# First full version of the fused pre-norm graph-attention kernel in raw engine blocks: split-precision projections, scores, masked softmax and weighted values over 128 graphs

A Trainium2 kernel in raw Bass, reviewed for correctness before it was run.

## The reference

~~~python
import numpy as np
import jax
import jax.numpy as jnp
def _softmax(x, axis=-1):
    return jax.nn.softmax(x, axis=axis)
def _gelu(x):
    return jax.nn.gelu(x, approximate=True)
def _silu(x):
    return jax.nn.silu(x)
def _sigmoid(x):
    return jax.nn.sigmoid(x)
def _layernorm(x, axis=-1, eps=1e-05):
    m = jnp.mean(x, axis=axis, keepdims=True)
    v = jnp.var(x, axis=axis, keepdims=True)
    return (x - m) / jnp.sqrt(v + eps)
def _scatter_add(tgt, idx, src, axis=0):
    return tgt.at[idx].add(src)
def _segment_sum(src, seg, n):
    return jax.ops.segment_sum(src, seg, n)
kernel_name = 'mk_adj_preln_d1_adj_r2_c952da'
def setup_inputs(seed: int=0):
    np.random.seed(seed)
    _w = jnp.asarray
    def _rec_inputs():
        import jax
        import jax.numpy as jnp
        _gk = jax.random.key(seed)
        x = -0.0001538 + 1 * jax.random.normal(jax.random.fold_in(_gk, 1), (128, 128, 384), jnp.float32)
        _a = jax.random.bernoulli(jax.random.fold_in(_gk, 2), 0.03125, (128, 128, 128))
        _a = jnp.logical_or(_a, jnp.swapaxes(_a, -1, -2))
        _a = jnp.logical_or(_a, jnp.eye(128, dtype=bool))
        _af = _a.astype(jnp.float32)
        _af = _af * jax.random.uniform(jax.random.fold_in(_gk, 3), (128, 128, 128), jnp.float32, 0.05, 0.999992)
        adj = _af
        return (x, adj)
    x, adj = _rec_inputs()
    def _L0_gnn_setup():
        import jax, jax.numpy as jnp
        import numpy as np
        B, N, D, H = (8, 512, 384, 12)
        HD = D // H
        def _split_heads(x):
            b, n, _ = x.shape
            return x.reshape(b, n, H, HD).transpose(0, 2, 1, 3)
        key = jax.random.key(seed)
        ks = jax.random.split(key, 10)
        input_graph = jax.random.normal(ks[0], (B, N, D), dtype=jnp.float32)
        u = jax.random.uniform(ks[1], (B, N, N), dtype=jnp.float32)
        keep = jax.random.uniform(ks[2], (B, N, N)) < 0.15
        adj = jnp.where(keep, u, 0.0)
        s = 1.0 / np.sqrt(D)
        Wq = jax.random.normal(ks[3], (D, D), dtype=jnp.float32) * s
        bq = jnp.zeros((D,), dtype=jnp.float32)
        Wk = jax.random.normal(ks[4], (D, D), dtype=jnp.float32) * s
        bk = jnp.zeros((D,), dtype=jnp.float32)
        Wv = jax.random.normal(ks[5], (D, D), dtype=jnp.float32) * s
        bv = jnp.zeros((D,), dtype=jnp.float32)
        beta = jnp.asarray(0.1, dtype=jnp.float32)
        return {'input_graph': input_graph, 'adj': adj, 'Wq': Wq, 'bq': bq, 'Wk': Wk, 'bk': bk, 'Wv': Wv, 'bv': bv, 'beta': beta}
    _L0_gnn_all = _L0_gnn_setup()
    _L0_gnn_in = {k: v for k, v in _L0_gnn_all.items() if k in ('Wq', 'bq', 'Wk', 'bk', 'Wv', 'bv', 'beta')}
    del _L0_gnn_all
    return {'x': x, 'adj': adj, 'L0_gnn_Wq': _L0_gnn_in['Wq'], 'L0_gnn_bq': _L0_gnn_in['bq'], 'L0_gnn_Wk': _L0_gnn_in['Wk'], 'L0_gnn_bk': _L0_gnn_in['bk'], 'L0_gnn_Wv': _L0_gnn_in['Wv'], 'L0_gnn_bv': _L0_gnn_in['bv'], 'L0_gnn_beta': _L0_gnn_in['beta']}
def reference(x, adj, L0_gnn_Wq, L0_gnn_bq, L0_gnn_Wk, L0_gnn_bk, L0_gnn_Wv, L0_gnn_bv, L0_gnn_beta):
    import jax
    import jax.numpy as jnp
    def _L0_gnn_ref(input_graph, adj, Wq, bq, Wk, bk, Wv, bv, beta):
        import jax, jax.numpy as jnp
        import numpy as np
        B, N, D, H = (8, 512, 384, 12)
        HD = D // H
        def _split_heads(x):
            b, n, _ = x.shape
            return x.reshape(b, n, H, HD).transpose(0, 2, 1, 3)
        q = _split_heads(input_graph @ Wq + bq)
        k = _split_heads(input_graph @ Wk + bk)
        v = _split_heads(input_graph @ Wv + bv)
        scores = jnp.einsum('bhqd,bhkd->bhqk', q, k) / jnp.sqrt(jnp.asarray(HD, input_graph.dtype))
        adj_e = adj[:, None, :, :]
        scores = scores + beta * adj_e
        scores = jnp.where(adj_e > 0, scores, jnp.asarray(-9000000000000000.0, scores.dtype))
        probs = jax.nn.softmax(scores, axis=-1)
        out = jnp.einsum('bhqk,bhkd->bhqd', probs, v)
        return out.transpose(0, 2, 1, 3).reshape(input_graph.shape[0], input_graph.shape[1], D)
    h = jnp.maximum(_layernorm(x, axis=-1), 0.0)
    x = x + _L0_gnn_ref(h, adj, L0_gnn_Wq, L0_gnn_bq, L0_gnn_Wk, L0_gnn_bk, L0_gnn_Wv, L0_gnn_bv, L0_gnn_beta)
    return x
_drawn_inputs = setup_inputs
def setup_inputs(seed=0):
    import zlib
    import numpy as np
    out = dict(_drawn_inputs(seed))
    spreads = {'L0_gnn_bq': (0.0, 0.744), 'L0_gnn_bk': (0.0, 0.8), 'L0_gnn_bv': (0.0, 0.1)}
    factors = {}
    for name, (base, spread) in spreads.items():
        noise = np.random.default_rng([zlib.crc32(name.encode()), seed]).standard_normal(out[name].shape)
        drawn = base * np.exp(spread * noise) if base else spread * noise
        out[name] = jnp.asarray(drawn.astype(out[name].dtype))
    for name, factor in factors.items():
        out[name] = (out[name] * factor).astype(out[name].dtype)
    return out
~~~

## The kernel

A first version; none has passed the check yet.

The kernel computes `x + attention(relu(layernorm(x)), adj)` for 128 graphs, four graphs to a step, in a software pipeline over 32 steps with hand-written semaphores on all five engines. A prologue bounds the weight columns, rebalances Q, K and V by powers of two, splits the weights into high and low parts, and prepares the transposed activations of step 0. Each step then projects its own graphs while attention runs on the previous step's, and it normalises and transposes the next step's input. Products are kept near fp32 by adding high-high, low-high and high-low terms.

~~~python
from contextlib import ExitStack
import concourse.bass as bass
from concourse import mybir
F32 = mybir.dt.float32
F32R = mybir.dt.float32r
BF16 = mybir.dt.bfloat16
FP16 = mybir.dt.float16
I32 = mybir.dt.int32
ALU = mybir.AluOpType
ACT = mybir.ActivationFunctionType
AX = mybir.AxisListType
HEADS = 12
EPS = 1e-5
MASKED = -9000000000000000.0
EXPONENT = 0x7F800000
BINADE = 1 << 23
def graph_attention_kernel(nc, x, adj, wq, bq, wk, bk, wv, bv, beta, out):
    GRAPHS, N, D = x.shape
    P = 128
    HD = D // HEADS
    HPC = P // HD
    CH = D // P
    G = 4
    STEPS = GRAPHS // G
    TOK = G * N
    SLOTS = G * CH
    SCALE = float(HD) ** -0.5
    VW = HD + 1
    BLOCKS = {"q": (0, 1, 0), "k": (0, 0, 1)}
    STACK = 3 * HD
    assert N == P and TOK == 512 and HPC * N == 512
    UNITS = ([("q", c) for c in range(CH)] + [("k", c) for c in range(CH)]
             + [("v", 0), ("v", 1), ("turn", 0), ("v", 2), ("turn", 1), ("v", 3), ("turn", 2)])
    NB = len(UNITS)
    PROJ = [u for u in UNITS if u[0] != "turn"]
    QK = 2 * CH
    NP = len(PROJ)
    PARTS = ((0, 0), (1, 0), (0, 1))
    MMS = CH * len(PARTS)
    ATOMS = []
    for o, (kind, n) in enumerate(UNITS):
        if kind == "turn":
            ATOMS.append((o, 0, 2 * TOK))
        else:
            ATOMS += [(o, m, D if kind == "v" else TOK) for m in range(MMS)]
    TOTAL = sum(a[2] for a in ATOMS)
    PIECES = [[] for _ in range(SLOTS)]
    done = 0
    for o, m, cost in ATOMS:
        runs = PIECES[(2 * done + cost) * SLOTS // (2 * TOTAL)]
        if runs and runs[-1][0] == o:
            runs[-1] = (o, runs[-1][1], m + 1)
        else:
            runs.append((o, m, m + 1))
        done += cost
    ENDED = [[o for o, a, b in PIECES[u] if UNITS[o][0] == "turn" or b == MMS] for u in range(SLOTS)]
    x_v = x.rearrange("(s j) t d -> s t j d", j=G)
    adj_v = adj.rearrange("(s j) q k -> s q j k", j=G)
    out_v = out.rearrange("(s j) t d -> s j t d", j=G)
    with ExitStack() as ctx:
        def sb(name, shape, dt):
            return ctx.enter_context(nc.sbuf_tensor(name, shape, dt))
        def sem(name):
            return ctx.enter_context(nc.semaphore(name))
        w = sb("w", [P, 2, CH, 3 * D], F32R)
        ones = sb("ones", [P, P], BF16)
        ident = sb("ident", [P, P], F32)
        b_row = sb("b_row", [P, 2, D], F32)
        bound = sb("bound", [P, 2, D], F32)
        gap = sb("gap", [P, 2, D], I32)
        b_scaled = sb("b_scaled", [P, 2, D], F32)
        bias_qk = sb("bias_qk", [P, 2, CH], F32)
        v_bound = sb("v_bound", [P, HEADS], F32)
        v_scale = sb("v_scale", [P, HEADS], F32)
        bv_row = sb("bv_row", [P, D], F32)
        beta_col = sb("beta_col", [P, 1], F32)
        half = sb("half", [P, G], F32)
        xs = sb("xs", [P, 2, G, D], F32)
        adjs = sb("adjs", [P, G, N], F32)
        mask = sb("mask", [P, 2, G, N], F32)
        xb = sb("xb", [P, 2, G, D], F32)
        stats = sb("stats", [P, G, 6], F32)
        mean_var = sb("mean_var", [P, G, 2], F32)
        var_eps = sb("var_eps", [P, G], F32)
        neg_mean = sb("neg_mean", [P, G], F32)
        rstd = sb("rstd", [P, G], F32)
        hn = sb("hn", [P, G, D], F32)
        hT = sb("hT", [P, 2, 2, CH, TOK], F32R)
        qT = sb("qT", [P, 2, CH, TOK], FP16)
        kT = sb("kT", [P, 2, CH, TOK], FP16)
        q_st = sb("q_st", [P, 2, HPC, CH, TOK], FP16)
        k_st = sb("k_st", [P, 2, HPC, CH, TOK], FP16)
        w_raw = (k_st[:].rearrange("p a i c t -> p (a i c t)").bitcast(F32)[:, 0:CH * 3 * D]
                 .rearrange("p (c n) -> p c n", c=CH))
        w_sq = (q_st[:].rearrange("p a i c t -> p (a i c t)").bitcast(BF16)[:, 0:CH * 3 * D]
                .rearrange("p (n c d) -> p n c d", n=3, c=CH))
        v_f = sb("v_f", [P, 2, D], F32)
        v1 = sb("v1", [P, 2, G, HEADS, VW], FP16)
        v2 = sb("v2", [P, 2, G, HEADS, HD], FP16)
        biased = sb("biased", [P, 2, HPC, N], F32)
        neg_max = sb("neg_max", [P, 2, HPC], F32)
        probs = sb("probs", [P, 2, HPC, N], F32)
        pT = sb("pT", [P, 2, 2, HPC, N], FP16)
        inv_sum = sb("inv_sum", [P, 2, HEADS], F32)
        on = sb("on", [P, 2, D], F32)
        ps_s = [ctx.enter_context(nc.psum_tensor(f"ps_s{b}", [P, 512], F32)) for b in range(2)]
        ps_t = [ctx.enter_context(nc.psum_tensor(f"ps_t{b}", [P, 512], F32)) for b in range(2)]
        ps_p = [ctx.enter_context(nc.psum_tensor(f"ps_p{b}", [P, 512], F32)) for b in range(2)]
        ps_o = [ctx.enter_context(nc.psum_tensor(f"ps_o{b}", [P, 512], F32)) for b in range(2)]
        ps_n = [ps_o[0], ps_o[1], ps_t[0]]
        ps_b = [ps_s[0], ps_s[1]]
        w_in = [sem(f"w_in{n}") for n in range(3)]
        small_in = sem("small_in")
        x_in = [sem(f"x_in{b}") for b in range(2)]
        adj_in = sem("adj_in")
        q_in = sem("q_in")
        k_in = sem("k_in")
        stored = [sem(f"stored{b}") for b in range(2)]
        consts_set = sem("consts_set")
        ident_zeroed = sem("ident_zeroed")
        w_squared = sem("w_squared")
        w_summed = sem("w_summed")
        qk_scaling = sem("qk_scaling")
        v_scaling = sem("v_scaling")
        b_scaled_done = sem("b_scaled_done")
        b_turned = sem("b_turned")
        bias_set = sem("bias_set")
        wq_scaled = sem("wq_scaled")
        wk_scaled = sem("wk_scaled")
        wv_scaled = sem("wv_scaled")
        w_high = sem("w_high")
        w_low = sem("w_low")
        stats_done = sem("stats_done")
        var_done = sem("var_done")
        eps_added = sem("eps_added")
        rstd_done = sem("rstd_done")
        normed = sem("normed")
        unlinked = sem("unlinked")
        mask_done = sem("mask_done")
        xb_done = sem("xb_done")
        h_turned = sem("h_turned")
        h_high = sem("h_high")
        h_low = sem("h_low")
        proj_done = sem("proj_done")
        qk_high = sem("qk_high")
        qk_low = sem("qk_low")
        v_copied = sem("v_copied")
        v_high = sem("v_high")
        v_split = sem("v_split")
        scores_done = sem("scores_done")
        biased_done = sem("biased_done")
        exp_done = sem("exp_done")
        turned = sem("turned")
        p_high_done = sem("p_high_done")
        p_low_done = sem("p_low_done")
        pv_done = sem("pv_done")
        inverted = sem("inverted")
        scaled = sem("scaled")
        added = sem("added")
        def wait(eng, s, value):
            if not isinstance(value, int) or value > 0:
                eng.wait_ge(s, value)
        def run_steps(eng, step):
            step(0, 0)
            step(1, 1)
            with eng.Fori(1, STEPS // 2 - 1) as pair:
                step(2 * pair, 0, True)
                step(2 * pair + 1, 1, True)
            step(STEPS - 2, 0)
            step(STEPS - 1, 1)
            step(STEPS, 0)
        def has(s, looped, first, last):
            return looped or first <= s <= last
        def rows_of(row):
            return row.rearrange("(o d) -> o d", o=1).broadcast_to([P, D])
        W_COLS = [slice(n * D, (n + 1) * D) for n in range(3)]
        block = ctx.enter_context(nc.Block())
        @block.sync
        def _(sp):
            for n, src in enumerate((wq, wk, wv)):
                sp.dma_start(w_raw[:, :, W_COLS[n]], src.rearrange("(c p) n -> p c n", p=P)).then_inc(w_in[n], 16)
            for n, src in enumerate((bq, bk)):
                sp.dma_start(b_row[:, n, :], rows_of(src)).then_inc(small_in, 16)
            sp.dma_start(bv_row[:], rows_of(bv)).then_inc(small_in, 16)
            sp.dma_start(beta_col[:], beta.broadcast_to([P, 1])).then_inc(small_in, 16)
            sp.dma_start(adjs[:], adj_v[0]).then_inc(adj_in, 16)
            sp.dma_start(xs[:, 1], x_v[1]).then_inc(x_in[1], 16)
            def spread(s, par, kind):
                n, src, dst, landed = (0, qT, q_st, q_in) if kind == "q" else (1, kT, k_st, k_in)
                wait(sp, scores_done, SLOTS * (s - 1))
                wait(sp, qk_low, QK * s + CH * (n + 1))
                sp.nop(nofuse=True)
                for b, part in enumerate(BLOCKS[kind]):
                    for i in range(HPC):
                        sp.dma_start(dst[HD * b:HD * (b + 1), par, i],
                                     src[HD * i:HD * (i + 1), part]).then_inc(landed, 16)
            def store(s, j):
                wait(sp, added, G * s + j + 1)
                sp.nop(nofuse=True)
                sp.dma_start(out_v[s, j], on[:, j % 2, :]).then_inc(stored[j % 2], 16)
            def step(s, par, looped=False):
                proj, attend = has(s, looped, 0, STEPS - 1), has(s, looped, 1, STEPS)
                if has(s, looped, 2, STEPS):
                    store(s - 2, G - 1)
                if has(s, looped, 0, STEPS - 3):
                    sp.wait_ge(xb_done, G * (s + 1))
                    sp.wait_ge(normed, G * (s + 1))
                    sp.nop(nofuse=True)
                    sp.dma_start(xs[:, par], x_v[s + 2]).then_inc(x_in[par], 16)
                if proj:
                    spread(s, par, "q")
                if attend:
                    store(s - 1, 0)
                if has(s, looped, 0, STEPS - 2):
                    sp.wait_ge(mask_done, s + 1)
                    sp.nop(nofuse=True)
                    sp.dma_start(adjs[:], adj_v[s + 1]).then_inc(adj_in, 16)
                if proj:
                    spread(s, par, "k")
                if attend:
                    store(s - 1, 1)
                    store(s - 1, 2)
                if s is STEPS:
                    store(s - 1, 3)
            run_steps(sp, step)
            for b in range(2):
                sp.wait_ge(stored[b], 16 * GRAPHS // 2)
        @block.gpsimd
        def _(pool):
            pool.memset(ident[:], 0.0).then_inc(ident_zeroed, 1)
            pool.memset(ones[:], 1.0).then_inc(consts_set, 1)
            pool.wait_ge(ident_zeroed, 1)
            pool.affine_select(out=ident[:], in_=ident[:], compare_op=ALU.not_equal, fill=1.0, base=0,
                               pattern=[[-1, P]], channel_multiplier=1).then_inc(consts_set, 1)
            pool.memset(half[:], -0.5).then_inc(consts_set, 1)
            pool.wait_ge(consts_set, 3)
            def rstd_of(s):
                wait(pool, var_done, G * (s + 1))
                wait(pool, normed, G * s)
                pool.nop(nofuse=True)
                pool.tensor_scalar(var_eps[:], mean_var[:, :, 1], EPS, None, ALU.add).then_inc(eps_added, 1)
                pool.tensor_scalar(neg_mean[:], mean_var[:, :, 0], -1.0, None, ALU.mult).then_inc(eps_added, 1)
                pool.wait_ge(eps_added, 2 * (s + 1))
                pool.tensor_tensor(rstd[:], var_eps[:], half[:], ALU.pow).then_inc(rstd_done, 1)
            def normalise(s, par):
                pool.wait_ge(rstd_done, s + 1)
                wait(pool, h_turned, CH * s)
                pool.nop(nofuse=True)
                for j in range(G):
                    pool.tensor_scalar(hn[:, j, :], xs[:, par, j, :], neg_mean[:, j:j + 1], rstd[:, j:j + 1],
                                       ALU.add, ALU.mult).then_inc(normed, 1)
            def add_bias(s, par, j):
                wait(pool, x_in[par], 8 * (s - par) + 16)
                wait(pool, added, G * (s - 2) + j + 1)
                pool.tensor_tensor(xb[:, par, j, :], xs[:, par, j, :], bv_row[:], ALU.add).then_inc(xb_done, 1)
            def split_v(s, par, j):
                wait(pool, pv_done, SLOTS * (s - 2) + CH * (j + 1))
                pool.wait_ge(v_copied, G * s + j + 1)
                pool.nop(nofuse=True)
                v32 = v_f[:, j % 2].rearrange("p (h d) -> p h d", d=HD)
                pool.tensor_copy(v1[:, par, j, :, 0:HD], v32).then_inc(v_high, 1)
                pool.wait_ge(v_high, G * s + j + 1)
                pool.tensor_tensor(v2[:, par, j], v32, v1[:, par, j, :, 0:HD], ALU.subtract).then_inc(v_split, 1)
            def add_x(s, par, j):
                pool.wait_ge(scaled, G * s + j + 1)
                pool.wait_ge(xb_done, G * s + j + 1)
                pool.tensor_tensor(on[:, j % 2, :], on[:, j % 2, :], xb[:, par, j, :], ALU.add).then_inc(added, 1)
            def step(s, par, looped=False):
                proj, attend = has(s, looped, 0, STEPS - 1), has(s, looped, 1, STEPS)
                if proj:
                    add_bias(s, par, 0)
                    add_bias(s, par, 1)
                if has(s, looped, 2, STEPS):
                    add_x(s - 2, par, G - 1)
                if proj:
                    add_bias(s, par, 2)
                    add_bias(s, par, 3)
                if has(s, looped, 0, STEPS - 2):
                    rstd_of(s + 1)
                    normalise(s + 1, 1 - par)
                if attend:
                    add_x(s - 1, 1 - par, 0)
                if proj:
                    split_v(s, par, 0)
                if attend:
                    add_x(s - 1, 1 - par, 1)
                if proj:
                    split_v(s, par, 1)
                    split_v(s, par, 2)
                if attend:
                    add_x(s - 1, 1 - par, 2)
                if proj:
                    split_v(s, par, 3)
                if s is STEPS:
                    add_x(s - 1, 1 - par, 3)
            rstd_of(0)
            normalise(0, 0)
            w_c = w_raw[:, :, W_COLS[1]]
            pool.wait_ge(w_squared, 2)
            pool.wait_ge(qk_scaling, 9)
            pool.tensor_tensor(w_c, w_c, gap[:, 1:2, :].bitcast(F32).broadcast_to([P, CH, D]),
                               ALU.mult).then_inc(wk_scaled, 1)
            pool.wait_ge(w_squared, 3)
            pool.wait_ge(v_scaling, 6)
            for c in range(CH):
                w_c = w_raw[:, c, W_COLS[2]].rearrange("p (h d) -> p h d", d=HD)
                pool.tensor_tensor(w_c, w_c, v_scale[:].rearrange("p (h o) -> p h o", o=1).broadcast_to([P, HEADS, HD]),
                                   ALU.mult).then_inc(wv_scaled, 1)
            for par in range(2):
                for j in range(G):
                    pool.tensor_copy(v1[:, par, j, :, HD], v_scale[:]).then_inc(consts_set, 1)
            pool.wait_ge(small_in, 16 * 4)
            run_steps(pool, step)
        @block.tensor
        def _(pe):
            def bank_free(s, o, looped):
                if not looped and s == 0 and o < 2:
                    pe.wait_ge(h_low, o + 2)
                    return
                before, last = (s, o - 2) if o >= 2 else (s - 1, o - 2 + NB)
                kind, n = UNITS[last]
                if kind == "turn" and not looped and before == STEPS - 1:
                    return
                if kind == "turn":
                    wait(pe, h_low, CH * (before + 1) + n + 1)
                elif kind == "v":
                    wait(pe, v_copied, G * before + n + 1)
                else:
                    wait(pe, qk_low, QK * before + last + 1)
            def turn(s, bank, c):
                pe.wait_ge(normed, G * (s + 1))
                for j in range(G):
                    mm = pe.transpose(bank[:, j * N:(j + 1) * N], hn[:, j, c * P:(c + 1) * P], ident[:])
                mm.then_inc(h_turned, 1)
            def project(s, par, o, first, end, looped):
                kind, n = UNITS[o]
                bank = ps_p[(par + o) % 2]
                if first == 0:
                    bank_free(s, o, looped)
                if first == 0 and o == 0:
                    pe.wait_ge(h_low, CH * (s + 1))
                if first == 0 and n == 0 and not looped and s == 0:
                    pe.wait_ge(w_low, ("q", "k", "v").index(kind) + 1)
                for m in range(first, end):
                    c, (a, b) = m // len(PARTS), PARTS[m % len(PARTS)]
                    if kind == "v":
                        dst, stationary, moving = bank[:, 0:D], hT[:, par, a, c, n * N:(n + 1) * N], w[:, b, c, 2 * D:3 * D]
                    else:
                        col = (D if kind == "k" else 0) + n * P
                        dst, stationary, moving = bank[:], w[:, a, c, col:col + P], hT[:, par, b, c, :]
                    mm = pe.matmul(dst, stationary, moving, start=m == 0, stop=m == MMS - 1)
                if end == MMS:
                    mm.then_inc(proj_done, 1)
            def scores(s, par, u):
                j, c, n = u // CH, u % CH, SLOTS * (s - 1) + u
                if u == 0:
                    pe.wait_ge(q_in, 16 * 3 * HPC * s)
                    pe.wait_ge(k_in, 16 * 3 * HPC * s)
                wait(pe, biased_done, HPC * (n - 1))
                for i in range(HPC):
                    mm = pe.matmul(ps_s[u % 2][:, i * N:(i + 1) * N], q_st[0:STACK, 1 - par, i, c, j * N:(j + 1) * N],
                                   k_st[0:STACK, 1 - par, i, c, j * N:(j + 1) * N], start=True, stop=True)
                mm.then_inc(scores_done, 1)
            def turn_probs(n, odd):
                pe.wait_ge(exp_done, HPC * (n + 1))
                wait(pe, p_low_done, n - 1)
                for i in range(HPC):
                    mm = pe.transpose(ps_t[odd][:, i * N:(i + 1) * N], probs[:, odd, i, :], ident[:])
                mm.then_inc(turned, 1)
            def values_of(g, vp, v, n, odd):
                j, c = v // CH, v % CH
                if c == 0:
                    wait(pe, scaled, G * g + j - 1)
                    pe.wait_ge(v_split, G * g + j + 1)
                pe.wait_ge(p_low_done, n + 1)
                for i in range(HPC):
                    h = c * HPC + i
                    o = ps_o[j % 2][:, h * VW:(h + 1) * VW]
                    high, low = pT[:, odd, 0, i, :], pT[:, odd, 1, i, :]
                    first, second = v1[:, vp, j, h, :], v2[:, vp, j, h, :]
                    pe.matmul(o, high, first, start=True, stop=False)
                    pe.matmul(o, low, first, start=False, stop=False)
                    mm = pe.matmul(o[:, 0:HD], high, second, start=False, stop=True)
                mm.then_inc(pv_done, 1)
            def step(s, par, looped=False):
                proj, attend = has(s, looped, 0, STEPS - 1), has(s, looped, 1, STEPS)
                ahead = has(s, looped, 0, STEPS - 2)
                drain = 2 if not looped and s == STEPS else 0
                for u in range(SLOTS + drain):
                    n = SLOTS * (s - 1) + u
                    if attend and u < SLOTS:
                        scores(s, par, u)
                    if attend and u - 1 < SLOTS and (looped or n >= 1):
                        turn_probs(n - 1, (u - 1) % 2)
                    if proj:
                        for o, first, end in PIECES[u]:
                            if UNITS[o][0] != "turn":
                                project(s, par, o, first, end, looped)
                            elif ahead:
                                bank_free(s, o, looped)
                                turn(s + 1, ps_p[(par + o) % 2], UNITS[o][1])
                    if attend and (looped or n >= 2):
                        late = u < 2
                        values_of(s - 1 - late, par if late else 1 - par, (u - 2) % SLOTS, n - 2, u % 2)
            pe.wait_ge(consts_set, 3)
            for n in range(2):
                pe.wait_ge(w_squared, n + 1)
                for c in range(CH):
                    mm = pe.matmul(ps_n[n][:, 0:D], ones[:], w_sq[:, n, c, :], start=c == 0, stop=c == CH - 1)
                mm.then_inc(w_summed, 1)
            for c in range(CH):
                if c == 2:
                    pe.wait_ge(h_low, 1)
                turn(0, ps_p[(c + 1) % 2], c)
            pe.wait_ge(w_squared, 3)
            for c in range(CH):
                mm = pe.matmul(ps_n[2][:, 0:D], ones[:], w_sq[:, 2, c, :], start=c == 0, stop=c == CH - 1)
            mm.then_inc(w_summed, 1)
            for n in range(2):
                pe.wait_ge(b_scaled_done, n + 1)
                for c in range(CH):
                    mm = pe.transpose(ps_b[n][:, c * P:(c + 1) * P], b_scaled[:, n, c * P:(c + 1) * P], ident[:])
                mm.then_inc(b_turned, 1)
            run_steps(pe, step)
        @block.scalar
        def _(act):
            act.dma_start(xs[:, 0], x_v[0]).then_inc(x_in[0], 16)
            def exps(s, u):
                n, odd = SLOTS * (s - 1) + u, u % 2
                wait(act, turned, n - 1)
                for i in range(HPC):
                    act.wait_ge(biased_done, HPC * n + i + 1)
                    act.activation(probs[:, odd, i, :], biased[:, odd, i, :], ACT.Exp,
                                   bias=neg_max[:, odd, i:i + 1], scale=-1.0).then_inc(exp_done, 1)
            def turn_high(s, par, bank, c):
                act.wait_ge(h_turned, CH * s + c + 1)
                wait(act, proj_done, NP * (s - 1))
                act.activation(hT[:, par, 0, c, :], bank[:], ACT.Relu).then_inc(h_high, 1)
            def high_part(s, par, o):
                kind, n = UNITS[o]
                bank = ps_p[(par + o) % 2]
                act.wait_ge(proj_done, NP * s + PROJ.index((kind, n)) + 1)
                if kind == "v":
                    wait(act, v_split, G * s + n - 1)
                    act.activation(v_f[:, n % 2, :], bank[:, 0:D], ACT.Copy).then_inc(v_copied, 1)
                    return
                if n == 0:
                    wait(act, q_in if kind == "q" else k_in, 16 * 3 * HPC * s)
                dst, b = (qT, 0) if kind == "q" else (kT, 1)
                act.activation(dst[:, 0, n, :], bank[:], ACT.Identity, bias=bias_qk[:, b, n:n + 1]).then_inc(qk_high, 1)
            def p_high(n, odd):
                act.wait_ge(turned, n + 1)
                wait(act, pv_done, n - 1)
                act.activation(pT[:, odd, 0], ps_t[odd][:].rearrange("p (h q) -> p h q", q=N),
                               ACT.Copy).then_inc(p_high_done, 1)
            def step(s, par, looped=False):
                proj, attend = has(s, looped, 0, STEPS - 1), has(s, looped, 1, STEPS)
                ahead = has(s, looped, 0, STEPS - 2)
                drain = 1 if not looped and s == STEPS else 0
                for u in range(SLOTS + drain):
                    n = SLOTS * (s - 1) + u
                    if attend and (looped or n >= 1):
                        p_high(n - 1, (u - 1) % 2)
                    if attend and u < SLOTS:
                        exps(s, u)
                    if proj:
                        for o in ENDED[u]:
                            if UNITS[o][0] != "turn":
                                high_part(s, par, o)
                            elif ahead:
                                turn_high(s + 1, 1 - par, ps_p[(par + o) % 2], UNITS[o][1])
            for n in range(3):
                act.wait_ge(w_in[n], 16)
                act.activation(w_sq[:, n], w_raw[:, :, W_COLS[n]], ACT.Square).then_inc(w_squared, 1)
            for n, (ready, count) in enumerate(((wq_scaled, 1), (wk_scaled, 1), (wv_scaled, CH))):
                act.wait_ge(ready, count)
                act.activation(w[:, 0, :, W_COLS[n]], w_raw[:, :, W_COLS[n]], ACT.Copy).then_inc(w_high, 1)
                if n == 0:
                    for c in range(CH):
                        turn_high(0, 0, ps_p[(c + 1) % 2], c)
            act.wait_ge(bias_set, 2)
            run_steps(act, step)
        @block.vector
        def _(dve):
            def moments(s, par, j):
                wait(dve, x_in[par], 8 * (s - par) + 16)
                wait(dve, var_done, G * (s - 1) + j + 1)
                dve.bn_stats(stats[:, j, :], xs[:, par, j, :]).then_inc(stats_done, 1)
            def variance(s, j):
                wait(dve, rstd_done, s)
                dve.wait_ge(stats_done, G * s + j + 1)
                dve.nop(nofuse=True)
                dve.bn_aggr(mean_var[:, j, :], stats[:, j, :]).then_inc(var_done, 1)
            def mask_unlinked(s, par):
                dve.wait_ge(adj_in, 16 * (s + 1))
                wait(dve, biased_done, HPC * SLOTS * (s - 1))
                dve.tensor_scalar(mask[:, par], adjs[:], 0.0, MASKED, ALU.is_le, ALU.mult).then_inc(unlinked, 1)
            def mask_linked(s, par):
                dve.wait_ge(unlinked, s + 1)
                dve.scalar_tensor_tensor(out=mask[:, par], in0=adjs[:], scalar=beta_col[:, 0:1], in1=mask[:, par],
                                         op0=ALU.mult, op1=ALU.add).then_inc(mask_done, 1)
            def turn_low(s, par, bank, c):
                dve.wait_ge(h_high, CH * s + c + 1)
                dve.scalar_tensor_tensor(out=hT[:, par, 1, c, :], in0=bank[:], scalar=0.0,
                                         in1=hT[:, par, 0, c, :].bitcast(F32), op0=ALU.max,
                                         op1=ALU.subtract).then_inc(h_low, 1)
            def low_part(s, par, o):
                kind, n = UNITS[o]
                bank = ps_p[(par + o) % 2]
                dve.wait_ge(qk_high, QK * s + o + 1)
                dst, b = (qT, 0) if kind == "q" else (kT, 1)
                dve.scalar_tensor_tensor(out=dst[:, 1, n, :], in0=bank[:], scalar=bias_qk[:, b, n:n + 1],
                                         in1=dst[:, 0, n, :], op0=ALU.add, op1=ALU.subtract).then_inc(qk_low, 1)
            def low_parts(s, par, u, ahead):
                for o in ENDED[u]:
                    if UNITS[o][0] in ("q", "k"):
                        low_part(s, par, o)
                    elif UNITS[o][0] == "turn" and ahead:
                        turn_low(s + 1, 1 - par, ps_p[(par + o) % 2], UNITS[o][1])
            def bias_scores(s, par, u):
                n, odd = SLOTS * (s - 1) + u, u % 2
                dve.wait_ge(scores_done, n + 1)
                wait(dve, exp_done, HPC * (n - 1))
                if u == 0:
                    dve.wait_ge(mask_done, s)
                dve.nop(nofuse=True)
                for i in range(HPC):
                    dve.tensor_tensor_reduce(out=biased[:, odd, i, :], in0=ps_s[odd][:, i * N:(i + 1) * N],
                                             in1=mask[:, 1 - par, u // CH, :], scale=-1.0, scalar=3.0e38, op0=ALU.add,
                                             op1=ALU.min, accum_out=neg_max[:, odd, i:i + 1]).then_inc(biased_done, 1)
            def p_low(n, odd):
                dve.wait_ge(p_high_done, n + 1)
                dve.tensor_tensor(pT[:, odd, 1], ps_t[odd][:].rearrange("p (h q) -> p h q", q=N), pT[:, odd, 0],
                                  ALU.subtract).then_inc(p_low_done, 1)
            def outputs(j):
                return ps_o[j % 2][:, 0:HEADS * VW].rearrange("p (h d) -> p h d", d=VW)
            def invert_sums(g, j):
                dve.wait_ge(pv_done, CH * (G * g + j + 1))
                wait(dve, scaled, G * g + j - 1)
                dve.reciprocal(inv_sum[:, j % 2, :], outputs(j)[:, :, HD]).then_inc(inverted, 1)
            def scale_out(g, j):
                dve.wait_ge(inverted, G * g + j + 1)
                wait(dve, stored[j % 2], 16 * (G // 2 * g + j // 2))
                dve.tensor_tensor(on[:, j % 2, :].rearrange("p (h d) -> p h d", d=HD), outputs(j)[:, :, 0:HD],
                                  inv_sum[:, j % 2, :].rearrange("p (h o) -> p h o", o=1).broadcast_to([P, HEADS, HD]),
                                  ALU.mult).then_inc(scaled, 1)
            def step(s, par, looped=False):
                proj, attend = has(s, looped, 0, STEPS - 1), has(s, looped, 1, STEPS)
                ahead = has(s, looped, 0, STEPS - 2)
                drain = 3 if not looped and s == STEPS else 0
                for u in range(SLOTS + drain):
                    n = SLOTS * (s - 1) + u
                    ended, late, j = attend and u % CH == 2 and (looped or n > CH), u < CH, (u // CH - 1) % G
                    if attend and u < SLOTS:
                        bias_scores(s, par, u)
                    if ended:
                        invert_sums(s - 1 - late, j)
                    if attend and (looped or n >= 1) and u - 1 < SLOTS:
                        p_low(n - 1, (u - 1) % 2)
                    if ended:
                        scale_out(s - 1 - late, j)
                    if proj and u == 4:
                        mask_unlinked(s, par)
                    if ahead and u < G:
                        moments(s + 1, 1 - par, u)
                    if proj and u >= 1:
                        low_parts(s, par, u - 1, ahead)
                    if ahead and u < G:
                        variance(s + 1, u)
                    if proj and u == 7:
                        mask_linked(s, par)
                    if proj and u == SLOTS - 1:
                        low_parts(s, par, u, ahead)
            dve.wait_ge(small_in, 16 * 4)
            dve.scalar_tensor_tensor(out=bound[:, 0, :], in0=b_row[:, 0, :], scalar=SCALE * SCALE, in1=b_row[:, 0, :],
                                     op0=ALU.mult, op1=ALU.mult).then_inc(qk_scaling, 1)
            dve.tensor_tensor(bound[:, 1, :], b_row[:, 1, :], b_row[:, 1, :], ALU.mult).then_inc(qk_scaling, 1)
            for j in range(G):
                moments(0, 0, j)
                variance(0, j)
            for n, scale in enumerate((D * SCALE * SCALE, float(D))):
                dve.wait_ge(w_summed, n + 1)
                dve.wait_ge(qk_scaling, n + 1)
                dve.scalar_tensor_tensor(out=bound[:, n, :], in0=ps_n[n][:, 0:D], scalar=scale, in1=bound[:, n, :],
                                         op0=ALU.mult, op1=ALU.add).then_inc(qk_scaling, 1)
            dve.wait_ge(qk_scaling, 4)
            dve.tensor_scalar(gap[:], bound[:].bitcast(I32), EXPONENT, None, ALU.bitwise_and).then_inc(qk_scaling, 1)
            dve.wait_ge(qk_scaling, 5)
            dve.tensor_tensor(gap[:, 0, :], gap[:, 1, :], gap[:, 0, :], ALU.subtract).then_inc(qk_scaling, 1)
            dve.wait_ge(qk_scaling, 6)
            dve.tensor_scalar(gap[:, 1, :], gap[:, 0, :], 2, -BINADE, ALU.arith_shift_right,
                              ALU.bitwise_and).then_inc(qk_scaling, 1)
            dve.wait_ge(qk_scaling, 7)
            dve.tensor_scalar(gap[:, 0, :], gap[:, 1, :], float(127 * BINADE), None, ALU.add).then_inc(qk_scaling, 1)
            dve.wait_ge(qk_scaling, 8)
            dve.tensor_scalar(gap[:, 1, :], gap[:, 0, :], -1.0, float(254 * BINADE), ALU.mult, ALU.add).then_inc(qk_scaling, 1)
            w_c = w_raw[:, :, W_COLS[0]]
            dve.scalar_tensor_tensor(out=w_c, in0=w_c, scalar=SCALE,
                                     in1=gap[:, 0:1, :].bitcast(F32).broadcast_to([P, CH, D]), op0=ALU.mult,
                                     op1=ALU.mult).then_inc(wq_scaled, 1)
            dve.scalar_tensor_tensor(out=b_scaled[:, 0, :], in0=b_row[:, 0, :], scalar=SCALE,
                                     in1=gap[:, 0, :].bitcast(F32), op0=ALU.mult, op1=ALU.mult).then_inc(b_scaled_done, 1)
            dve.wait_ge(qk_scaling, 9)
            dve.tensor_tensor(b_scaled[:, 1, :], b_row[:, 1, :], gap[:, 1, :].bitcast(F32),
                              ALU.mult).then_inc(b_scaled_done, 1)
            for n in range(2):
                dve.wait_ge(b_turned, n + 1)
                dve.tensor_copy(bias_qk[:, n, :], ps_b[n][:, 0:D].rearrange("p (c r) -> p c r", r=P)[:, :, 0]).then_inc(bias_set, 1)
            dve.wait_ge(w_summed, 3)
            dve.tensor_reduce(v_bound[:], ps_n[2][:, 0:D].rearrange("p (h d) -> p h d", d=HD), AX.X,
                              ALU.max).then_inc(v_scaling, 1)
            v_bits, scale_bits = v_bound[:].bitcast(I32), v_scale[:].bitcast(I32)
            dve.wait_ge(v_scaling, 1)
            dve.tensor_scalar(scale_bits, v_bits, EXPONENT, None, ALU.bitwise_and).then_inc(v_scaling, 1)
            dve.wait_ge(v_scaling, 2)
            dve.tensor_scalar(v_bits, scale_bits, -1.0, float(147 * BINADE), ALU.mult, ALU.add).then_inc(v_scaling, 1)
            dve.wait_ge(v_scaling, 3)
            dve.tensor_scalar(scale_bits, v_bits, 1, -BINADE, ALU.arith_shift_right, ALU.bitwise_and).then_inc(v_scaling, 1)
            dve.wait_ge(v_scaling, 4)
            dve.tensor_scalar(v_bits, scale_bits, float(127 * BINADE), None, ALU.add).then_inc(v_scaling, 1)
            dve.wait_ge(v_scaling, 5)
            dve.tensor_scalar(v_scale[:], v_bound[:], 2.0 ** -14, 2.0 ** 15, ALU.max, ALU.min).then_inc(v_scaling, 1)
            for n in range(3):
                dve.wait_ge(w_high, n + 1)
                dve.tensor_tensor(w[:, 1, :, W_COLS[n]], w_raw[:, :, W_COLS[n]], w[:, 0, :, W_COLS[n]].bitcast(F32),
                                  ALU.subtract).then_inc(w_low, 1)
                if n == 0:
                    for c in range(CH):
                        turn_low(0, 0, ps_p[(c + 1) % 2], c)
            dve.wait_ge(bias_set, 2)
            run_steps(dve, step)
_INS = ["x", "adj", "L0_gnn_Wq", "L0_gnn_bq", "L0_gnn_Wk", "L0_gnn_bk", "L0_gnn_Wv", "L0_gnn_bv", "L0_gnn_beta"]
def kernel(**inputs):
    import numpy as np
    import concourse.bacc as bacc
    from concourse.bass_utils import run_bass_kernel_spmd
    nc = bacc.Bacc("TRN2", target_bir_lowering=False, num_devices=1)
    arrays, args = {}, []
    for name in _INS:
        a = np.ascontiguousarray(inputs[name])
        if a.ndim == 0:
            a = a.reshape(1, 1)
        arrays[f"in_{name}"] = a
        args.append(nc.dram_tensor(f"in_{name}", a.shape, mybir.dt.from_np(a.dtype), kind="ExternalInput").ap())
    shape = arrays["in_x"].shape
    args.append(nc.dram_tensor("out", shape, F32, kind="ExternalOutput").ap())
    graph_attention_kernel(nc, *args)
    return run_bass_kernel_spmd(nc, [arrays], core_ids=[0]).results[0]["out"]
~~~

## The check

The check is the build for the chip, then a run in the instruction-level simulator with its race detector on. The run must end, and the outputs must be finite and agree with the reference within bounds. The ways it can end:

A. it passes
B. a data race: two accesses to the same memory (SBUF, PSUM or DRAM) that nothing orders, a PSUM bank conflict among them
C. a semaphore race: a wait that different increments can meet, or an increment or clear that is not ordered with a wait and can change what the wait sees
D. deadlock or hang: instructions wait on each other for ever, whether the build finds the cycle, the simulator stops, or the run times out
E. NaN or inf turns up in an output or on the way
F. wrong values: finite, but they differ from the reference by more than the check allows
G. a read of memory that was never written or still holds another tile's data, or an access out of bounds
H. the build refuses the kernel: no space, an operand or instruction that the hardware rules do not allow, or a check of the builder such as low-precision accumulation
I. the chip stops the program with an error

## The review, before the run

**Setup order across engines (least trusted).** The prologue is straight-line code on in-order engines, so its waits must admit one global order.

- PE issues the first two `w_summed` groups and then the three step-0 turns. `ps_p` has two banks and turns 0 and 2 share `ps_p[1]`, so PE executes `if c == 2: pe.wait_ge(h_low, 1)`.
- Only after that wait does PE reach the third `w_summed` group and the bias transposes that do `mm.then_inc(b_turned, 1)`.
- `h_low` is incremented only in `turn_low`. Its first call on DVE is inside the final `for n in range(3)` loop of the DVE prologue, under `if n == 0`.
- Before that loop DVE must pass `dve.wait_ge(b_turned, n + 1)` for n = 0 and 1, and then `dve.wait_ge(w_summed, 3)`.

With real values, PE finishes turns 0 and 1 with `w_summed` = 2 and `b_turned` = 0, and stops for `h_low` ≥ 1. DVE finishes `wq_scaled` and both `b_scaled_done`, and stops for `b_turned` ≥ 1 with `h_low` = 0. Neither can move.

No other engine can break the cycle:
- ACT completes `w_high` 1 and `turn_high` for c = 0 and 1, then waits for `h_turned` ≥ 3.
- Pool scales K, then waits for `v_scaling` ≥ 6, which DVE has not started.
- SP waits for `xb_done` ≥ 4 in step 0, which Pool reaches only after its prologue.

All five engines are stuck before any projection. Nothing on the path depends on data.

**Events before the stall.**
- `w_raw` lies over `k_st` and `w_sq` over `q_st`. The sizes fit: 13,824 and 6,912 bytes within 24,576 each. Squaring, summing and scaling are ordered through `w_in`, `w_squared` and `w_summed`.
- `qk_scaling` counts 1 to 9, with a wait before each dependent DVE read. Exponent arithmetic uses multiples of 2^23, exact in the fp32 ALU.
- `small_in` waits for all four loads (64). `consts_set` ≥ 3 needs all three Pool constants.
- `rstd_of(0)` and `normalise(0, 0)` follow `var_done` ≥ 4 and do not touch the cycle.

**Steady state, safe on paper.**
- `PIECES` ends units in slots 1, 2, 3, 4, 6, 7, 8, 9, 9, 10, 10, 11, 11. Thirteen units is odd, so the `ps_p` parity alternates across steps, and `bank_free` names the right last user.
- `ps_s` is released by `biased_done` ≥ 4(n−1), `ps_t` by `p_low_done` ≥ n−1, and `ps_o` by `scaled`. ACT and DVE reads of one bank are ordered by `p_high_done`, `qk_high` and `h_high`.
- `q_in` and `k_in` gain 192 per step. ACT waits for the previous 192 before rewriting `qT` or `kT`, so groups of transfers do not overlap on one semaphore.
- `x_in`, `adj_in`, `stored` and `added` match their loads and stores. The loop covers steps 2 to 29, inside every `has` range.

**Space and operands.** SBUF totals about 192 KiB per partition against roughly 208 KiB usable (the Trainium skill, "SBUF — State Buffer"). PSUM uses exactly eight banks, and about 52 semaphores are taken. Pool touches no PSUM, and no DVE instruction takes two PSUM tensors. Less certain for the builder are Pool `ALU.pow` and the negative integer immediate `-BINADE`.

**Numerics.** Each row has a self-link of at least 0.05, so the row maximum is a real score and masked terms underflow to zero. Heads in `ps_o` accumulate one at a time, so a `start=True` that clears the bank's written-bits does not disturb an open group. The third matmul, the one with `stop=True`, writes only 32 of 33 columns; the skill's PSUM page says the last flag has no observable effect on hardware.

Chances: A 2%, B 3%, C 1%, D 86%, E 1%, F 1%, G 1%, H 4%, I 1%.

Forecast: D

## The result

The version deadlocked.

~~~text
DeadlockException: Deadlock detected!
simulate(): machine quiescent with 31 timeline(s) still parked — deadlock:
  core 0 I-3676: parked on SemWait { wait: SyncWait { sync_type: semaphore, id: 133, ant_name: Some("h_turned"), wait_mode: sem_ge_imm, wait_value: Some(3), wait_reg: None }, receive_overhead_ns: 8 }
  core 0 I-3678: parked on DeviceAcquire { device: Engine { engine: Activation, component: WAIT_STAGE }, role: OTHER, parts: DeviceParts { mask: 65535, mode: 0 } }
  core 0 I-3680: parked on DeviceAcquire { device: Engine { engine: Activation, component: WAIT_STAGE }, role: OTHER, parts: DeviceParts { mask: 65535, mode: 0 } }
  core 0 I-3682: parked on DeviceAcquire { device: Engine { engine: Activation, component: WAIT_STAGE }, role: OTHER, parts: DeviceParts { mask: 65535, mode: 0 } }
  core 0 I-480: parked on SemWait { wait: SyncWait { sync_type: semaphore, id: 116, ant_name: Some("v_scaling"), wait_mode: sem_ge_imm, wait_value: Some(6), wait_reg: None }, receive_overhead_ns: 35 }
  core 0 I-481: parked on DeviceAcquire { device: Engine { engine: Pool, component: WAIT_STAGE }, role: OTHER, parts: DeviceParts { mask: 65535, mode: 0 } }
  core 0 I-482: parked on DeviceAcquire { device: Engine { engine: Pool, component: WAIT_STAGE }, role: OTHER, parts: DeviceParts { mask: 65535, mode: 0 } }
  core 0 I-483: parked on DeviceAcquire { device: Engine { engine: Pool, component: WAIT_STAGE }, role: OTHER, parts: DeviceParts { mask: 65535, mode: 0 } }
  core 0 I-484: parked on DeviceAcquire { device: Engine { engine: Pool, component: WAIT_STAGE }, role: OTHER, parts: DeviceParts { mask: 65535, mode: 0 } }
  core 0 I-485: parked on DeviceAcquire { device: Engine { engine: Pool, component: WAIT_STAGE }, role: OTHER, parts: DeviceParts { mask: 65535, mode: 0 } }
  core 0 I-486: parked on DeviceAcquire { device: Engine { engine: Pool, component: WAIT_STAGE }, role: OTHER, parts: DeviceParts { mask: 65535, mode: 0 } }
  core 0 I-487: parked on DeviceAcquire { device: Engine { engine: Pool, component: WAIT_STAGE }, role: OTHER, parts: DeviceParts { mask: 65535, mode: 0 } }
  core 0 I-488: parked on DeviceAcquire { device: Engine { engine: Pool, component: WAIT_STAGE }, role: OTHER, parts: DeviceParts { mask: 65535, mode: 0 } }
  core 0 I-5173: parked on SemWait { wait: SyncWait { sync_type: semaphore, id: 118, ant_name: Some("b_turned"), wait_mode: sem_ge_imm, wait_value: Some(1), wait_reg: None }, receive_overhead_ns: 7 }
  core 0 I-5175: parked on DeviceAcquire { device: Engine { engine:
~~~

## The repair

A later version passed the same check. Against the failing version:

~~~diff
--- before.py
+++ after.py
@@ -109,6 +109,7 @@
         ps_o = [ctx.enter_context(nc.psum_tensor(f"ps_o{b}", [P, 512], F32)) for b in range(2)]
         ps_n = [ps_o[0], ps_o[1], ps_t[0]]
         ps_b = [ps_s[0], ps_s[1]]
+        ps_h = [ps_p[0], ps_p[1], ps_t[1]]
         w_in = [sem(f"w_in{n}") for n in range(3)]
         small_in = sem("small_in")
         x_in = [sem(f"x_in{b}") for b in range(2)]
@@ -188,6 +189,7 @@
             def spread(s, par, kind):
                 n, src, dst, landed = (0, qT, q_st, q_in) if kind == "q" else (1, kT, k_st, k_in)
                 wait(sp, scores_done, SLOTS * (s - 1))
+                sp.nop(nofuse=True)
                 wait(sp, qk_low, QK * s + CH * (n + 1))
                 sp.nop(nofuse=True)
                 for b, part in enumerate(BLOCKS[kind]):
@@ -315,7 +317,7 @@
         def _(pe):
             def bank_free(s, o, looped):
                 if not looped and s == 0 and o < 2:
-                    pe.wait_ge(h_low, o + 2)
+                    pe.wait_ge(h_low, o + 1)
                     return
                 before, last = (s, o - 2) if o >= 2 else (s - 1, o - 2 + NB)
                 kind, n = UNITS[last]
@@ -403,19 +405,13 @@
                         late = u < 2
                         values_of(s - 1 - late, par if late else 1 - par, (u - 2) % SLOTS, n - 2, u % 2)
             pe.wait_ge(consts_set, 3)
-            for n in range(2):
+            for n in range(3):
                 pe.wait_ge(w_squared, n + 1)
                 for c in range(CH):
                     mm = pe.matmul(ps_n[n][:, 0:D], ones[:], w_sq[:, n, c, :], start=c == 0, stop=c == CH - 1)
                 mm.then_inc(w_summed, 1)
             for c in range(CH):
-                if c == 2:
-                    pe.wait_ge(h_low, 1)
-                turn(0, ps_p[(c + 1) % 2], c)
-            pe.wait_ge(w_squared, 3)
-            for c in range(CH):
-                mm = pe.matmul(ps_n[2][:, 0:D], ones[:], w_sq[:, 2, c, :], start=c == 0, stop=c == CH - 1)
-            mm.then_inc(w_summed, 1)
+                turn(0, ps_h[c], c)
             for n in range(2):
                 pe.wait_ge(b_scaled_done, n + 1)
                 for c in range(CH):
@@ -472,12 +468,11 @@
             for n in range(3):
                 act.wait_ge(w_in[n], 16)
                 act.activation(w_sq[:, n], w_raw[:, :, W_COLS[n]], ACT.Square).then_inc(w_squared, 1)
+            for c in range(CH):
+                turn_high(0, 0, ps_h[c], c)
             for n, (ready, count) in enumerate(((wq_scaled, 1), (wk_scaled, 1), (wv_scaled, CH))):
                 act.wait_ge(ready, count)
                 act.activation(w[:, 0, :, W_COLS[n]], w_raw[:, :, W_COLS[n]], ACT.Copy).then_inc(w_high, 1)
-                if n == 0:
-                    for c in range(CH):
-                        turn_high(0, 0, ps_p[(c + 1) % 2], c)
             act.wait_ge(bias_set, 2)
             run_steps(act, step)
         @block.vector
@@ -603,9 +598,6 @@
             dve.wait_ge(qk_scaling, 9)
             dve.tensor_tensor(b_scaled[:, 1, :], b_row[:, 1, :], gap[:, 1, :].bitcast(F32),
                               ALU.mult).then_inc(b_scaled_done, 1)
-            for n in range(2):
-                dve.wait_ge(b_turned, n + 1)
-                dve.tensor_copy(bias_qk[:, n, :], ps_b[n][:, 0:D].rearrange("p (c r) -> p c r", r=P)[:, :, 0]).then_inc(bias_set, 1)
             dve.wait_ge(w_summed, 3)
             dve.tensor_reduce(v_bound[:], ps_n[2][:, 0:D].rearrange("p (h d) -> p h d", d=HD), AX.X,
                               ALU.max).then_inc(v_scaling, 1)
@@ -620,13 +612,15 @@
             dve.tensor_scalar(v_bits, scale_bits, float(127 * BINADE), None, ALU.add).then_inc(v_scaling, 1)
             dve.wait_ge(v_scaling, 5)
             dve.tensor_scalar(v_scale[:], v_bound[:], 2.0 ** -14, 2.0 ** 15, ALU.max, ALU.min).then_inc(v_scaling, 1)
+            for c in range(CH):
+                turn_low(0, 0, ps_h[c], c)
+            for n in range(2):
+                dve.wait_ge(b_turned, n + 1)
+                dve.tensor_copy(bias_qk[:, n, :], ps_b[n][:, 0:D].rearrange("p (c r) -> p c r", r=P)[:, :, 0]).then_inc(bias_set, 1)
             for n in range(3):
                 dve.wait_ge(w_high, n + 1)
                 dve.tensor_tensor(w[:, 1, :, W_COLS[n]], w_raw[:, :, W_COLS[n]], w[:, 0, :, W_COLS[n]].bitcast(F32),
                                   ALU.subtract).then_inc(w_low, 1)
-                if n == 0:
-                    for c in range(CH):
-                        turn_low(0, 0, ps_p[(c + 1) % 2], c)
             dve.wait_ge(bias_set, 2)
             run_steps(dve, step)
 _INS = ["x", "adj", "L0_gnn_Wq", "L0_gnn_bq", "L0_gnn_Wk", "L0_gnn_bk", "L0_gnn_Wv", "L0_gnn_bv", "L0_gnn_beta"]
~~~

## Which parts matter

Each of these was run through the same check:

- the repair without its part at lines 191 to 318 (from `wait(sp, qk_low, QK * s + CH * (n + 1))`) of the failing version: passed the check
- the repair without its part at lines 406 to 418 (from `for n in range(2):`) of the failing version: read memory that it had not written, or went out of bounds ("RuntimeError: Attempt to read data for psum tensor ps_p0 (id: 5) accessed memory that's partially uninitialized")
- the repair without its part at lines 478 to 608 (from `if n == 0:`) of the failing version: failed with a data race ("RaceCondition: Single-core race (core 0) / WRITE(hT) without proper synchronization with prior op WRITE(hT) which is Activation instruction #5, but this WRITE is only synchronized with Activation instructions through #4. / Prior Instruction I-3681 : ACT Activation wait:S[h_turned]>=1 out=[dt.float32r@hT_set:[[6144, 128], [1, 512]]] in=[dt.float32@ps_p0_set:[[512, 128], [1, 512]], 0, 1, 0] func=ActivationFunctionType.Relu  update:S[h_high]++1")
- only the part of the repair at lines 112 to 112 (from `w_in = [sem(f"w_in{n}") for n in range(3)]`) of the failing version: deadlocked, as before
- only the part of the repair at lines 191 to 318 (from `wait(sp, qk_low, QK * s + CH * (n + 1))`) of the failing version: deadlocked, as before
- only the part of the repair at lines 478 to 608 (from `if n == 0:`) of the failing version: deadlocked, as before

## Why

**The fault.** The prologues of TensorE and the Vector engine each put the signal the other needs behind a wait for that other engine. Each prologue runs once, in program order.

PE in code order:
1. two column-sum groups, taking `w_summed` to 2;
2. `turn(0, ps_p[(c + 1) % 2], c)` for c = 0 and 1;
3. at c = 2, `pe.wait_ge(h_low, 1)`, because turns 0 and 2 share `ps_p[1]`;
4. turn 2, the third `w_summed` group, then the transposes that do `mm.then_inc(b_turned, 1)`.

DVE in code order:
1. the Q/K scaling, ending with both `b_scaled_done`;
2. `dve.wait_ge(b_turned, n + 1)` for n = 0, 1;
3. `dve.wait_ge(w_summed, 3)` and the six `v_scaling` steps;
4. the last loop, where `if n == 0` calls `turn_low`, the only place that raises `h_low`.

PE therefore waits at its step 3 for DVE's step 4, and DVE waits at its step 2 for PE's step 4. Both semaphores stay at 0. Removing the `b_turned` wait alone would not help: DVE would next stop at `w_summed` ≥ 3, with the count at 2.

**The message.** I-5173 is parked on `b_turned` ≥ 1, which is DVE's wait for n = 0. I-3676 is ACT's `turn_high` for c = 2, parked on `h_turned` ≥ 3 because PE issued only two turns. I-480 is Pool's wait for `v_scaling` ≥ 6, which DVE has not begun. The `WAIT_STAGE` lines printed whole are further Activation and Pool instructions, parked on their engine's wait stage rather than on a semaphore. The print is cut before any PE line, so PE's park on `h_low` is read from the code.

**The repair.** The PE part, with `ps_h = [ps_p[0], ps_p[1], ps_t[1]]`, gives each turn its own bank. PE then needs no `h_low` wait before it raises `b_turned`. That edge of the cycle is gone, so this is a cure.

PE also issues the third `w_summed` group before the turns. DVE now calls `turn_low` before the `b_turned` waits, and ACT does `turn_high` before the weight copies. These change the order of the three prologues; no clean run tests whether they are needed.

**The runs of parts.**
- Without the part at 191–318 (the extra `sp.nop` and `h_low, o + 1`) the check passes, so those lines have nothing to do with the fault. `o + 2` matched the old banks and is only stricter with the new ones, and unit 0 waits for `h_low` ≥ 3 anyway.
- Without the PE part, PE writes turn 0 into `ps_p[1]` while ACT, released by `h_turned` ≥ 1, reads `ps_h[0]`, which is `ps_p[0]`. That is the uninitialised read of `ps_p0`. By the code this mix would also still hang, since `w_summed` 3 again follows the `h_low` wait; the run stopped earlier.
- Without the part at 478–608, the named prior write takes its input from `ps_p0` after `h_turned` ≥ 1, so it is the new `turn_high` for c = 0. The old ACT block stayed as well and writes the same `hT` again. That race comes from the mixture and was not in the failing version.
- The definition of `ps_h` alone (112), 191–318 alone and 478–608 alone all still deadlock. All three leave PE's `h_low` wait in place.

**Not settled.** No run isolates the move of `turn_low` on DVE, the move of the third sum group, or the new place of `turn_high`. By the code, two smaller repairs should each break the cycle: three banks on all three engines with the `h_low` wait dropped, or `turn_low` alone moved ahead of DVE's `b_turned` waits. Both are not run.

## On a chip

By the code it would hang a chip too: neither count depends on data or timing, and each engine sits before the increment the other waits for. This rests on the code and on the Trainium skill's "Debugging Trainium Hangs", which names an unsatisfiable set of semaphore waits as a cause of kernel hangs; no chip run is shown.

## The review in hindsight

The forecast and the cause were both right. The deciding step was to write the two prologues out in code order with real counts: "PE finishes turns 0 and 1 with `w_summed` = 2 and `b_turned` = 0, and stops for `h_low` ≥ 1. DVE finishes `wq_scaled` and both `b_scaled_done`, and stops for `b_turned` ≥ 1 with `h_low` = 0."

The review then followed the other engines and predicted ACT at `h_turned` ≥ 3 and Pool at `v_scaling` ≥ 6. The tool printed exactly those two parks, and `b_turned` ≥ 1 besides. It also listed `dve.wait_ge(w_summed, 3)` as a second DVE wait whose increment lies behind PE's `h_low` wait.

The two builder doubts, Pool `ALU.pow` and `-BINADE`, came to nothing: both remain in the version that passed. They were marked as doubts with a small chance. The steady state it called safe is, apart from one extra `sp.nop` and one first-step wait value, the same in that version. No real flaw is visible.

## What to carry to other kernels

When a scratch bank is reused in a straight-line prologue, the wait that frees it adds an edge between two engines. List each engine's waits and increments in code order, and check that no wait ahead of an increment depends, directly or through other engines, on an increment that the engine stopped for it makes only behind that stop. A spare bank can remove that edge from the prologue, as here, but every engine that names the bank must change together: with only PE left on the old banks, ACT read PSUM that had not been written.
